# A change to a kernel

A Trainium2 kernel in raw Bass. Each change is traced through the code before it is run; then its result is given, and at the end why.

## The inputs

From the reference program:

~~~python
kernel_name = 'mk_sandwich_d1_jaxref_r4_ce00f2'
~~~

The reference program's inputs, by name, type and shape:

~~~text
L0_attn_x: float32 [8, 1024, 256]
L0_attn_norm_w: float32 [256]
L0_attn_in_proj_w: float32 [3080, 256]
L0_attn_conv_w: float32 [2560, 4]
L0_attn_conv_b: float32 [2560]
L0_attn_dt_bias: float32 [8]
L0_attn_A_log: float32 [8]
L0_attn_D_skip: float32 [8]
L0_attn_gnorm_w: float32 [512]
L0_attn_out_proj_w: float32 [256, 512]
L0_ffn_W_up: float32 [1024, 256]
L0_ffn_W_down: float32 [256, 1024]
L0_ffn_W_q: float32 [512, 256]
L0_ffn_keys: float32 [4, 64, 2, 64]
L0_ffn_down_embed: float32 [1024, 256]
L0_ffn_up_embed: float32 [1024, 256]
~~~

## The kernel

This version passes the check below. Parts that the changes do not touch are left out, as marked.

~~~python
from contextlib import ExitStack
import concourse.bass as bass
from concourse import mybir
P = 128
ALU = mybir.AluOpType
ACT = mybir.ActivationFunctionType
BF16 = mybir.dt.bfloat16
F32 = mybir.dt.float32
U32 = mybir.dt.uint32
AX_X = mybir.AxisListType.X
D = 256
DK = D // P
# ... lines 13 to 18 left out
TAPS = 4
CHUNK = 128
CH = 2
# ... lines 22 to 35 left out
EPS = 1e-5
# ... lines 37 to 39 left out
    def __init__(self, sem, per=1):
        self.sem, self.per = sem, per
    def at(self, group, k=0):
        return group * self.per + k + 1
def later(group):
    return not (isinstance(group, int) and group == 0)
# ... lines 46 to 48 left out
    def one(self):
        self.n += 1
        return 1
    def restart(self):
        self.n = 0
def sandwich(nc, x, in_wT, norm_w, conv_w, conv_b, dt_bias, A_log, D_skip, gnorm_w, out_wT,
# ... lines 55 to 59 left out
    with ExitStack() as ctx:
        def sb(name, shape, dt=F32):
            return ctx.enter_context(nc.sbuf_tensor(name, shape, dt))
        def sem(name):
            return ctx.enter_context(nc.semaphore(name))
        def sig(name, per=1):
            return Sig(sem(name), per)
        w_in = sb("w_in", [P, DK, PROJ])
        w_out = sb("w_out", [P, INNER // P, D])
        w_up = sb("w_up", [P, DK, FF])
        w_down = sb("w_down", [P, FT, D])
        w_de = sb("w_de", [P, DK, EXPERTS])
        w_ue = sb("w_ue", [P, ET, D])
# ... lines 73 to 86 left out
        half_neg = sb("half_neg", [P, 2 * CH])
        x_in = sb("x_in", [P, CH, D])
        x_res = sb("x_res", [P, CH, D])
        u = sb("u", [P, CH, D])
        hn = sb("hn", [P, CH, D])
# ... lines 92 to 119 left out
        mv2 = sb("mv2", [P, CH, 2])
# ... lines 121 to 127 left out
        ve3 = sb("ve3", [P, CH])
# ... lines 129 to 133 left out
        rs3 = sb("rs3", [P, CH])
# ... lines 135 to 147 left out
        v = sb("v", [P, CH, D])
        x1 = sb("x1", [P, CH, D])
        x1_late = sb("x1_late", [P, CH, D])
        h2T = sb("h2T", [P, DK, TOK])
        hid = sb("hid", [P, FT, TOK])
        sim = sb("sim", [P, CH, 2, RH, KEYS])
        s8 = sb("s8", [P, CH, 2, RH, TOP])
        i8 = sb("i8", [P, CH * RH, TOP], U32)
        i8b = sb("i8b", [P, CH * RH, TOP], BF16)
        ee = sb("ee", [P, CH * RH, XD + KEYS + 2 * TOP])
        prod = sb("prod", [P, CH * RH, NC])
        p8 = sb("p8", [P, CH * RH, TOP])
        chosen = sb("chosen", [P, CH * RH, NC])
        psel = sb("psel", [P, CH * RH, NC])
        den = sb("den", [P, CH * RH])
        rden = sb("rden", [P, CH, RH])
        cmask = sb("cmask", [P, CH * RH, TOP])
        clz = sb("clz", [P, CH, RH, NC])
        cls = sb("cls", [P, RH, NC])
        clsum = sb("clsum", [P, CH])
        last_a = sb("last_a", [P, 1])
        Em = sb("Em", [P, CH * RH, XD, KEYS])
        W = sb("W", [P, EXPERTS])
        WT = sb("WT", [P, ET, P])
        f = sb("f", [P, CH, D])
        fst = sb("fst", [P, CH, 6])
# ... lines 174 to 179 stand in the diff
        loaded_c = sem("loaded_c")
        loaded_in, loaded_out, loaded_w = sem("loaded_in"), sem("loaded_out"), sem("loaded_w")
        consts = sem("consts")
        folded = sem("folded")
        simw_ps, simw_sb = sem("simw_ps"), sem("simw_sb")
        x_loaded, xres_loaded = sem("x_loaded"), sem("xres_loaded")
        x_read = sig("x_read")
        stored = sem("stored")
        own_dve, own_act, own_pool = sem("own_dve"), sem("own_act"), sem("own_pool")
        arrived_dve, arrived_act, arrived_pool = sem("arrived_dve"), sem("arrived_act"), sem("arrived_pool")
        stats1, root1, u_done = sig("stats1"), sig("root1"), sig("u_done")
        hn_done, hT_ps, hT_sb = sig("hn_done"), sig("hT_ps"), sig("hT_sb")
        dt_ps, dt_sb, dt_abs, dte_done, da_done = (sig(n) for n in ("dt_ps", "dt_sb", "dt_abs", "dte_done", "da_done"))
        parts_done = sig("parts_done")
        cum_ps, cum_sb, cum_diff, ecum_done = (sig(n) for n in ("cum_ps", "cum_sb", "cum_diff", "ecum_done"))
        pair_ps, pair_begun = sig("pair_ps", PAIRS), sig("pair_begun", PAIRS)
        halo_taken, halo_kept, halo_summed = sig("halo_taken", PAIRS), sig("halo_kept"), sig("halo_summed")
        conv_done, silu_done = sig("conv_done", TILES), sig("silu_done", PAIRS)
        rows_ps, decay_done = sig("rows_ps", 2 * CH), sig("decay_done", 2 * CH)
        X_ps, X_sb, z_ps, z_done = sig("X_ps", CH), sig("X_sb", CH), sig("z_ps", CH), sig("z_done", CH)
        Bt_ps, Bt_sb = sig("Bt_ps", 2 * CH), sig("Bt_sb", 2 * CH)
        sc_ps, sL_done = sig("sc_ps", 2 * CH), sig("sL_done", 2 * CH)
        Yi_ps, Yi_read = sig("Yi_ps", CH), sig("Yi_read", CH)
        Xdt_done, Xw_done = sig("Xdt_done", CH), sig("Xw_done", CH)
        S_ps, H_scaled, H_done, H_kept = sig("S_ps", CH), sig("H_scaled", CH), sig("H_done", CH), sig("H_kept")
        bounds_done = sig("bounds_done")
        Yn_ps, Yn_read = sig("Yn_ps", CH), sig("Yn_read", CH)
        y_done, sq_done = sig("y_done", CH), sig("sq_done", CH)
        yT_ps, yT_sb = sig("yT_ps", CH), sig("yT_sb", CH)
        rooty, out_ps, out_read = sig("rooty"), sig("out_ps", CH), sig("out_read")
        stats3, root3, stats4, root4 = sig("stats3"), sig("root3"), sig("stats4"), sig("root4")
        h2_done, h2T_ps, h2T_sb, xres_read = sig("h2_done"), sig("h2T_ps"), sig("h2T_sb"), sig("xres_read")
        sim_ps, sim_sb = sig("sim_ps", CH), sig("sim_sb", CH)
        A_ps = sig("A_ps", CH)
        up_ps, up_done = sig("up_ps", FT // 2), sig("up_done", FT // 2)
        earg_done, ee_done, rden_done = sig("earg_done", CH), sig("ee_done"), sig("rden_done")
        E_done, P_done, Zs_done = (sig(n, CH * RH) for n in ("E_done", "P_done", "Zs_done"))
        Z_done = sig("Z_done", CH * RH)
        clz_done, cls_done = sig("clz_done", CH), sig("cls_done", CH)
        W_part, W_done = sig("W_part", CH * (RH - 1)), sig("W_done", CH)
        WT_ps, WT_sb = sig("WT_ps", 2 * CH), sig("WT_sb", 2 * CH)
# ... lines 221 to 226 stand in the diff
        def heads3(ap):
            return ap.rearrange("p (h d) -> p h d", h=HEADS)
        @block.sync
        def _(sp):
            sp.dma_start(x_in[:], xv[0]).then_inc(x_loaded, 16)
            sp.dma_start(nw[:], norm_w).then_inc(loaded_c, 16)
            sp.dma_start(gw[:], gnorm_w).then_inc(loaded_c, 16)
            sp.dma_start(cw[:], conv_w).then_inc(loaded_c, 16)
            sp.dma_start(cb[:], conv_b).then_inc(loaded_c, 16)
            sp.dma_start(head_c[:, 0, :], dt_bias).then_inc(loaded_c, 16)
            sp.dma_start(head_c[:, 1, :], A_log).then_inc(loaded_c, 16)
            sp.dma_start(head_c[:, 2, :], D_skip).then_inc(loaded_c, 16)
            sp.dma_start(hid[0:64, :, :], wq).then_inc(loaded_c, 16)
            sp.dma_start(xbcT[0:64, 0:2, :], keysT).then_inc(loaded_c, 16)
            sp.dma_start(w_in[:], in_wT).then_inc(loaded_in, 16)
            sp.dma_start(w_out[:], out_wT).then_inc(loaded_out, 16)
            sp.dma_start(w_up[:], upT).then_inc(loaded_w, 16)
            sp.dma_start(w_de[:], down_eT).then_inc(loaded_w, 16)
            sp.dma_start(w_down[:], downT).then_inc(loaded_w, 16)
            sp.dma_start(w_ue[:], up_e).then_inc(loaded_w, 16)
            def rows_of(g, more):
                if later(g):
                    sp.wait_ge(xres_read.sem, xres_read.at(g - 1))
                sp.dma_start(x_res[:], xv[g]).then_inc(xres_loaded, 16)
                if more:
                    sp.wait_ge(x_read.sem, x_read.at(g))
# ... lines 253 to 267 left out
        def _(pool):
# ... lines 269 to 281 left out
            nc.gpsimd.memset(half_neg[:], -0.5).then_inc(own_pool, own.one())
# ... lines 283 to 312 left out
            pool.sem_inc(consts, 1)
            pool.sem_clear(own_pool)
            own.restart()
            def mixer_norm(g):
                pool.wait_ge(stats1.sem, stats1.at(g))
                pool.sem_inc(arrived_pool, 1)
                nc.gpsimd.tensor_scalar(ve[:, 0:CH], mv1[:, :, 1], EPS, None, ALU.add).then_inc(own_pool, own.one())
                nc.gpsimd.tensor_scalar(ve[:, CH:], mv1[:, :, 1], 1.0 + EPS, EPS * EPS, ALU.mult, ALU.add)\
# ... lines 321 to 325 left out
                nc.gpsimd.tensor_tensor(rs12[:], ve[:], half_neg[:], ALU.pow).then_inc(own_pool, own.one())
                pool.sem_inc(arrived_pool, 1)
# ... lines 328 to 332 left out
            def mixer_halo(g):
# ... lines 334 to 341 left out
                nc.gpsimd.tensor_tensor(halo_sum[:, :, 0:2], halo_sum[:, :, 0:2], halo_part[:], ALU.add)\
# ... lines 343 to 347 left out
                nc.gpsimd.tensor_tensor(halo_sum[:, :, 0:1], halo_sum[:, :, 0:1], halo_part[:, :, 0:1], ALU.add)\
                    .then_inc(own_pool, own.one())
                pool.wait_ge(own_pool, own.n)
                nc.gpsimd.tensor_tensor(halo_sum[:], halo_sum[:], bc(cb[:], 2, TAPS - 1), ALU.add)\
                    .then_inc(halo_summed.sem, 1)
            def mixer_dt_abs(g):
                pool.wait_ge(dt_sb.sem, dt_sb.at(g))
                nc.gpsimd.tensor_tensor(dt0[:], dtp[:], bc(head_c[:, 0, :], 1, CH), ALU.add)\
# ... lines 356 to 359 left out
                nc.gpsimd.tensor_tensor(dt1[:], dt2[:], dt0[:], ALU.subtract).then_inc(dt_abs.sem, 1)
            def mixer_dt(g):
                pool.wait_ge(dte_done.sem, dte_done.at(g))
                pool.sem_inc(arrived_pool, 1)
                nc.gpsimd.tensor_scalar(dt1[:], dte[:], 2.0, None, ALU.add).then_inc(own_pool, own.one())
                pool.wait_ge(own_pool, own.n)
                nc.gpsimd.tensor_tensor(dts[:], dt1[:], minus1[:], ALU.pow).then_inc(own_pool, own.one())
# ... lines 367 to 371 left out
                nc.gpsimd.tensor_scalar(dta[:], dte2[:], 2.0 / 17, 2.0 / 15, ALU.mult, ALU.add)\
                    .then_inc(own_pool, own.one())
                for n in (13, 11, 9, 7, 5, 3, 1):
# ... lines 375 to 377 left out
                    nc.gpsimd.tensor_scalar(dta[:], dta[:], 2.0 / n, None, ALU.add).then_inc(own_pool, own.one())
# ... lines 379 to 384 left out
                nc.gpsimd.tensor_tensor(dts[:], dta[:], dt2[:], ALU.add).then_inc(own_pool, own.one())
# ... lines 386 to 392 left out
            def mixer_cum(g):
                pool.wait_ge(cum_sb.sem, cum_sb.at(g))
                nc.gpsimd.tensor_tensor(cum[:, 1], cum[:, 2], cum[:, 0], ALU.subtract).then_inc(own_pool, own.one())
# ... lines 396 to 398 left out
                pool.sem_inc(arrived_pool, 1)
                nc.gpsimd.tensor_scalar(ncum[:], cum[:, 0], -1.0, None, ALU.mult).then_inc(cum_diff.sem, 1)
            def mixer_parts(g):
                if later(g):
                    pool.wait_ge(rows_ps.sem, rows_ps.at(g - 1, 2 * CH - 1))
                pool.sem_inc(arrived_pool, 1)
# ... lines 405 to 409 left out
                nc.gpsimd.tensor_tensor(cum_rest[:], cum_rest[:], cumT[:], ALU.add).then_inc(own_pool, own.one())
# ... lines 411 to 416 left out
                nc.gpsimd.tensor_tensor(cum_parts[:], cum_rest[:], cumT[:], ALU.add).then_inc(parts_done.sem, 1)
            def mixer_keep(g):
# ... lines 419 to 422 left out
                pool.sem_inc(arrived_pool, 1)
                nc.gpsimd.tensor_scalar(H[:], H[:], keep[:, 0:1], keep[:, 1:2], ALU.min, ALU.max)\
                    .then_inc(H_kept.sem, 1)
            def mixer_scale(g, c):
                pool.wait_ge(X_sb.sem, X_sb.at(g, c))
                if c or later(g):
                    pool.wait_ge(Yn_ps.sem, Yn_ps.at(g, c - 1))
                pool.wait_ge(da_done.sem, da_done.at(g))
                nc.gpsimd.tensor_tensor(heads3(Xdt[:]), heads3(Xt[:]), bc(dts[:, c, :], 2, HD), ALU.mult)\
                    .then_inc(Xdt_done.sem, 1)
                pool.wait_ge(Xdt_done.sem, Xdt_done.at(g, c))
                pool.wait_ge(ecum_done.sem, ecum_done.at(g))
                if c or later(g):
                    pool.wait_ge(S_ps.sem, S_ps.at(g, c - 1))
                nc.gpsimd.tensor_tensor(heads3(Xw[:]), heads3(Xdt[:]), bc(ecum[:, 1, c, :], 2, HD), ALU.mult)\
                    .then_inc(Xw_done.sem, 1)
            def mixer_decay(g, c):
                if c == 0:
                    pool.wait_ge(H_kept.sem, H_kept.at(g))
                else:
                    pool.wait_ge(H_done.sem, H_done.at(g, c - 1))
                pool.wait_ge(ecum_done.sem, ecum_done.at(g))
                pool.wait_ge(Yi_ps.sem, Yi_ps.at(g, c))
                nc.gpsimd.tensor_tensor(heads3(H[:]), heads3(H[:]), bc(ecum[:, 2, c, :], 2, HD), ALU.mult)\
                    .then_inc(H_scaled.sem, 1)
            def mixer_root_y(g):
                pool.wait_ge(sq_done.sem, sq_done.at(g, CH - 1))
                pool.sem_inc(arrived_pool, 1)
                nc.gpsimd.tensor_scalar(vey[:], ssq[:], 1.0 / INNER, EPS, ALU.mult, ALU.add)\
# ... lines 452 to 463 stand in the diff
                    pool.wait_ge(h2_done.sem, h2_done.at(t - 1))
                pool.sem_inc(arrived_pool, 1)
                nc.gpsimd.tensor_scalar(ve4[:], mv3[:, :, 1], EPS, None, ALU.add).then_inc(own_pool, own.one())
                nc.gpsimd.tensor_scalar(neg_mean4[:], mv3[:, :, 0], -1.0, None, ALU.mult).then_inc(own_pool, own.one())
                pool.wait_ge(own_pool, own.n)
                nc.gpsimd.tensor_tensor(rs4[:], ve4[:], half_neg[:, 0:CH], ALU.pow).then_inc(own_pool, own.one())
                pool.wait_ge(own_pool, own.n)
                nc.gpsimd.tensor_tensor(shift4[:], rs4[:], neg_mean4[:], ALU.mult).then_inc(root4.sem, 1)
            def weigh(e, c, *heads):
                for h in heads:
                    k = c * RH + h
                    if h == 0:
                        pool.wait_ge(ee_done.sem, ee_done.at(e))
                    if h == 0 and c == 0:
                        pool.wait_ge(rden_done.sem, rden_done.at(e))
                    if later(e):
                        pool.wait_ge(W_part.sem, W_part.at(e - 1, c * (RH - 1) + max(h - 1, 0)))
                    nc.gpsimd.tensor_tensor(Em[:, k], bc(ee[:, k, 0:XD], 2, KEYS),
                                            bc(ee[:, k, XD:XD + KEYS], 1, XD), ALU.mult).then_inc(E_done.sem, 1)
            def collect(e, c, *heads):
                flat = [Em[:, c * RH + h].rearrange("p a b -> p (a b)") for h in range(RH)]
                for h in heads:
                    if h == 1:
                        pool.wait_ge(Zs_done.sem, Zs_done.at(e, c * RH))
                        if c or later(e):
                            pool.wait_ge(WT_ps.sem, WT_ps.at(e, 2 * (c - 1) + 1))
# ... lines 490 to 492 left out
                    nc.gpsimd.tensor_tensor(W[:], flat[0] if h == 1 else W[:], flat[h], ALU.add)\
                        .then_inc(W_part.sem, 1)
                    if h == RH - 1:
                        pool.wait_ge(cls_done.sem, cls_done.at(e, c))
                        pool.wait_ge(W_part.sem, W_part.at(e, c * (RH - 1) + RH - 2))
                        nc.gpsimd.tensor_tensor(W[:, EXPERTS - 1:], W[:, EXPERTS - 1:], clsum[:, c:c + 1], ALU.add)\
                            .then_inc(W_done.sem, 1)
            def do_group(g, e, f, n):
                a, b, c = g is not None, e is not None, f is not None
                if a:
                    mixer_dt_abs(g)
                if b:
                    tail_root4(e)
                if c:
                    collect(f, 0, 2, 3)
                if a:
                    mixer_dt(g)
                    mixer_keep(g)
                if c:
                    collect(f, 1, 1, 2, 3)
                if a:
                    mixer_cum(g)
                    mixer_parts(g)
                if n is not None:
                    mixer_norm(n)
                    mixer_halo(n)
                if a:
                    mixer_scale(g, 0)
                if b:
                    weigh(e, 0, 0)
                if a:
                    mixer_decay(g, 0)
                if b:
                    weigh(e, 0, 1, 2, 3)
# ... lines 527 to 533 stand in the diff
                    weigh(e, 1, 0, 1)
                if a:
                    mixer_root_y(g)
# ... lines 537 to 543 stand in the diff
                pool.sem_clear(own_pool)
                own.restart()
            mixer_norm(0)
            mixer_halo(0)
            do_group(0, None, None, 1)
            do_group(1, 0, None, 2)
            do_group(2, 1, 0, 3)
            with pool.Fori(3, NG - 1) as g:
                do_group(g, g - 1, g - 2, g + 1)
            do_group(NG - 1, NG - 2, NG - 3, None)
            do_group(None, NG - 1, NG - 2, None)
            do_group(None, None, NG - 1, None)
        @block.scalar
        def _(act):
            own = Steps()
            act.wait_ge(loaded_c, 16 * 9)
            nc.scalar.activation(neg_a[:], head_c[:, 1, :], ACT.Exp).then_inc(own_act, own.one())
            act.wait_ge(own_act, own.n)
            nc.scalar.mul(neg_a[:], neg_a[:], -1.0).then_inc(own_act, own.one())
            for k in range(DK):
                act.wait_ge(simw_ps, k + 1)
                nc.scalar.activation(w_sim[:, k, :], ring[k][:, :], ACT.Copy).then_inc(own_act, own.one())
            act.wait_ge(own_act, own.n)
            act.sem_inc(simw_sb, 1)
            act.wait_ge(own_act, own.n)
            act.sem_clear(own_act)
            own.restart()
            def mixer_norm(g, t):
# ... lines 572 to 576 left out
                for c in range(CH):
                    last = nc.scalar.activation(hn[:, c, :], x_in[:, c, :], ACT.Identity,
                                                scale=rs12[:, CH + c:CH + c + 1], bias=shift12[:, CH + c:CH + c + 1])
                last.then_inc(hn_done.sem, 1)
            def mixer_u(g):
# ... lines 582 to 584 left out
                for c in range(CH):
                    last = nc.scalar.activation(u[:, c, :], x_in[:, c, :], ACT.Identity,
                                                scale=rs12[:, c:c + 1], bias=shift12[:, c:c + 1])
                last.then_inc(u_done.sem, 1)
                act.wait_ge(u_done.sem, u_done.at(g))
                act.sem_inc(x_read.sem, 1)
            def mixer_hT(g):
# ... lines 592 to 594 left out
                nc.scalar.activation(hT[:], yb[:].rearrange("p (k t) -> p k t", k=DK), ACT.Copy)\
                    .then_inc(hT_sb.sem, 1)
            def mixer_dt(g):
# ... lines 598 to 600 left out
                nc.scalar.activation(dtp[:], yb[:, 0:CH * HEADS].rearrange("p (c h) -> p c h", c=CH), ACT.Copy)\
                    .then_inc(dt_sb.sem, 1)
            def mixer_dt_exp(g):
                act.wait_ge(dt_abs.sem, dt_abs.at(g))
                nc.scalar.activation(dte[:], dt1[:], ACT.Exp, scale=-1.0).then_inc(dte_done.sem, 1)
# ... lines 606 to 609 left out
            def mixer_pair(g, j):
# ... lines 611 to 615 left out
                nc.scalar.activation(halo[:, 2 * j:2 * j + 2, :],
                                     ps[:].rearrange("p (a t) -> p a t", a=2)[:, :, TOK - TAPS + 1:], ACT.Copy)\
# ... lines 618 to 620 left out
                for a in range(2):
                    t = 2 * j + a
                    last = nc.scalar.activation(acc[:, r, a], ps[:, a * TOK:(a + 1) * TOK], ACT.Identity,
                                                scale=cw[:, t, TAPS - 1:TAPS], bias=cb[:, t:t + 1])
                last.then_inc(pair_begun.sem, 1)
            def mixer_cum(g):
# ... lines 627 to 630 left out
                nc.scalar.activation(cum[:, 0:3:2],
                                     yb[:, 0:2 * CH * HEADS].rearrange("p (a c h) -> p a c h", a=2, c=CH), ACT.Copy)
                nc.scalar.activation(cumT[:], yb[:, P:2 * P], ACT.Copy).then_inc(cum_sb.sem, 1)
# ... lines 634 to 638 left out
            def mixer_decay(g, c):
                for q in range(2):
# ... lines 641 to 644 left out
                    for i in range(4):
                        h = 4 * q + i
                        last = nc.scalar.activation(Ldec[:, h, :], pairb[q][:, i * P:(i + 1) * P], ACT.Exp,
                                                    bias=ncum[:, c, h:h + 1])
                    last.then_inc(decay_done.sem, 1)
            def mixer_move(g, c):
# ... lines 651 to 653 left out
                nc.scalar.activation(Xt[:], ring[c][:], ACT.Copy).then_inc(X_sb.sem, 1)
            def mixer_B(g, c):
                for q in range(2):
# ... lines 657 to 659 left out
                    nc.scalar.activation(Btok[:, 4 * q:4 * q + 4, :],
                                         pairb[q][:].rearrange("p (h t) -> p h t", h=4), ACT.Copy)\
                        .then_inc(Bt_sb.sem, 1)
            def mixer_z(g, c):
                act.wait_ge(z_ps.sem, z_ps.at(g, c))
                if later(g):
                    act.wait_ge(sq_done.sem, sq_done.at(g - 1, c))
                nc.scalar.activation(zs[:, c], ring[c][:], ACT.Silu).then_inc(z_done.sem, 1)
            def mixer_square(g, c):
                act.wait_ge(y_done.sem, y_done.at(g, c))
                if c == 0 and later(g):
                    act.wait_ge(rooty.sem, rooty.at(g - 1))
                nc.scalar.activation(zs[:, c], yv[:, c], ACT.Square, accum_out=ssq[:, c:c + 1])\
                    .then_inc(sq_done.sem, 1)
            def mixer_yT(g, c):
                act.wait_ge(yT_ps.sem, yT_ps.at(g, c))
                if later(g):
                    act.wait_ge(out_ps.sem, out_ps.at(g - 1, c))
                nc.scalar.activation(yT[:, c], pairb[c][:], ACT.Copy).then_inc(yT_sb.sem, 1)
            def tail_norm(t, g):
                act.wait_ge(root4.sem, root4.at(t))
                act.wait_ge(hT_ps.sem, hT_ps.at(t if g is None else g))
                for c in range(CH):
                    last = nc.scalar.activation(hn[:, c, :], x1[:, c, :], ACT.Identity, scale=rs4[:, c:c + 1],
                                                bias=shift4[:, c:c + 1])
                last.then_inc(h2_done.sem, 1)
            def tail_keep(t):
# ... lines 687 to 693 stand in the diff
                    act.wait_ge(A_ps.sem, A_ps.at(t - 1, CH - 1))
                nc.scalar.activation(h2T[:], yb[:].rearrange("p (k t) -> p k t", k=DK), ACT.Copy)\
                    .then_inc(h2T_sb.sem, 1)
            def ffn_sim(e, c):
                act.wait_ge(sim_ps.sem, sim_ps.at(e, c))
                if later(e):
                    act.wait_ge(earg_done.sem, earg_done.at(e - 1, c))
                nc.scalar.activation(sim[:, c].rearrange("p a h k -> p (a h k)"), yb[:], ACT.Copy)\
                    .then_inc(sim_sb.sem, 1)
            def ffn_up(e, j):
                act.wait_ge(up_ps.sem, up_ps.at(e, j))
                if later(e):
                    act.wait_ge(down_ps.sem, down_ps.at(e - 1, CH - 1))
                nc.scalar.activation(hid[:, 2 * j:2 * j + 2, :], yb[:].rearrange("p (a t) -> p a t", a=2), ACT.Silu)\
                    .then_inc(up_done.sem, 1)
            def ffn_exp(e):
                act.wait_ge(earg_done.sem, earg_done.at(e, CH - 1))
                nc.scalar.activation(ee[:], ee[:], ACT.Exp).then_inc(ee_done.sem, 1)
            def ffn_experts(e, c, *heads):
                if 0 in heads:
                    act.wait_ge(clz_done.sem, clz_done.at(e, c))
                    if c or later(e):
                        act.wait_ge(cls_done.sem, cls_done.at(e, c - 1))
                    if later(e):
                        act.wait_ge(W_done.sem, W_done.at(e - 1, c))
                    nc.scalar.activation(cls[:], clz[:, c], ACT.Silu, accum_out=clsum[:, c:c + 1])\
                        .then_inc(cls_done.sem, 1)
                for h in heads:
                    act.wait_ge(Z_done.sem, Z_done.at(e, c * RH + h))
                    flat = Em[:, c * RH + h].rearrange("p a b -> p (a b)")
                    nc.scalar.activation(flat, flat, ACT.Silu, scale=rden[:, c, h:h + 1]).then_inc(Zs_done.sem, 1)
            def ffn_WT(e, c):
                for q in range(2):
                    act.wait_ge(WT_ps.sem, WT_ps.at(e, 2 * c + q))
                    if c:
                        act.wait_ge(out_part.sem, out_part.at(e))
                    elif later(e):
                        act.wait_ge(f_ps.sem, f_ps.at(e - 1))
# ... lines 732 to 742 stand in the diff
                    for j in js:
                        if a:
                            if j >= 2:
                                silu(g, j - 2)
                            mixer_pair(g, j)
                pairs(0, 1)
                if a:
                    mixer_dt(g)
                pairs(2)
                if a:
                    mixer_u(g)
                if b:
                    tail_norm(e, g)
                pairs(3)
                if b:
                    tail_h2T(e)
                if a:
                    mixer_dt_exp(g)
                    mixer_z(g, 0)
                    mixer_z(g, 1)
                if b:
                    ffn_sim(e, 0)
                if c:
                    ffn_experts(f, 1, 0)
                pairs(4)
                if b:
                    ffn_sim(e, 1)
                if c:
                    ffn_experts(f, 1, 1)
                pairs(5)
                if c:
                    ffn_experts(f, 1, 2)
# ... lines 775 to 779 left out
                if c:
                    ffn_experts(f, 1, 3)
                if b:
                    ffn_up(e, 1)
                pairs(7)
                if a:
                    mixer_cum(g)
                pairs(8)
                if b:
                    ffn_up(e, 2)
                pairs(9)
                if b:
                    ffn_up(e, 3)
                if a:
                    silu(g, PAIRS - 2)
                    silu(g, PAIRS - 1)
                    mixer_move(g, 0)
                if c:
                    ffn_WT(f, 1)
                if b:
                    ffn_exp(e)
                if a:
                    mixer_exp(g)
                    mixer_decay(g, 0)
                if n is not None:
                    mixer_norm(n, e)
                if a:
                    mixer_B(g, 0)
                if n is not None:
                    mixer_hT(n)
# ... lines 810 to 817 stand in the diff
                if b:
                    tail_keep(e)
# ... lines 820 to 825 stand in the diff
                    mixer_yT(g, 1)
                    mixer_square(g, 1)
                if b:
                    ffn_experts(e, 0, 2, 3)
            mixer_norm(0, None)
            mixer_hT(0)
            do_group(0, None, None, 1)
            do_group(1, 0, None, 2)
            do_group(2, 1, 0, 3)
            with act.Fori(3, NG - 1) as g:
                do_group(g, g - 1, g - 2, g + 1)
            do_group(NG - 1, NG - 2, NG - 3, None)
            do_group(None, NG - 1, NG - 2, None)
            do_group(None, None, NG - 1, None)
        @block.vector
        def _(dve):
            own = Steps()
            V = nc.vector
            dve.wait_ge(loaded_c, 16 * 9)
            dve.wait_ge(loaded_in, 16)
            for k in range(DK):
                last = V.tensor_scalar(w_in[:, k, :], w_in[:, k, :], nw[:, k:k + 1], None, ALU.mult)
                last.then_inc(own_dve, own.one())
            dve.wait_ge(own_dve, own.n)
            dve.sem_inc(folded, 1)
            dve.wait_ge(consts, 1)
            dve.wait_ge(own_dve, own.n)
            dve.sem_clear(own_dve)
            own.restart()
            def mixer_stats(g):
                dve.wait_ge(x_loaded, 16 * (g + 1))
                if later(g):
                    dve.wait_ge(root1.sem, root1.at(g - 1))
                for c in range(CH):
                    V.bn_stats(lnst[:, c, :], x_in[:, c, :]).then_inc(own_dve, own.one())
# ... lines 861 to 873 left out
            def mixer_conv(g, j):
# ... lines 875 to 880 left out
                for a in range(2):
                    t = 2 * j + a
                    V.scalar_tensor_tensor(acc[:, r, a, 0:TAPS - 1], ps[:, a * TOK:a * TOK + TAPS - 1],
                                           cw[:, t, TAPS - 1:TAPS], halo_sum[:, t, :], ALU.mult, ALU.add)\
                        .then_inc(own_dve, own.one())
                before = [0, 0]
                for k in range(TAPS - 1):
                    ahead = TAPS - 1 - k
                    for a in range(2):
# ... lines 890 to 892 left out
                        ins = V.scalar_tensor_tensor(acc[:, r, a, ahead:], ps[:, a * TOK:(a + 1) * TOK - ahead],
                                                     cw[:, t, k:k + 1], acc[:, r, a, ahead:], ALU.mult, ALU.add)
# ... lines 895 to 914 left out
            def mixer_step(g, c):
                dve.wait_ge(H_scaled.sem, H_scaled.at(g, c))
                dve.wait_ge(S_ps.sem, S_ps.at(g, c))
                V.tensor_tensor(H[:], H[:], ring[c][:], ALU.add).then_inc(H_done.sem, 1)
            def mixer_gate(g, c):
                dve.wait_ge(Yi_read.sem, Yi_read.at(g, c))
                dve.wait_ge(Yn_ps.sem, Yn_ps.at(g, c))
                V.tensor_tensor(yv[:, c], yv[:, c], yb[:], ALU.add).then_inc(Yn_read.sem, 1)
                dve.wait_ge(Yn_read.sem, Yn_read.at(g, c))
                dve.wait_ge(z_done.sem, z_done.at(g, c))
                V.tensor_tensor(yv[:, c], yv[:, c], zs[:, c], ALU.mult).then_inc(y_done.sem, 1)
            def tail_sum(t):
                dve.wait_ge(rooty.sem, rooty.at(t))
                dve.wait_ge(u_done.sem, u_done.at(t))
                dve.wait_ge(out_ps.sem, out_ps.at(t, CH - 1))
                if later(t):
                    dve.wait_ge(xres_read.sem, xres_read.at(t - 1))
                for c in range(CH):
                    last = V.scalar_tensor_tensor(v[:, c, :], pairb[0][:, c * D:(c + 1) * D], rsy[:, c:c + 1],
                                                  u[:, c, :], ALU.mult, ALU.add)
                last.then_inc(out_read.sem, 1)
                dve.wait_ge(out_read.sem, out_read.at(t))
                for c in range(CH):
                    V.bn_stats(sumst[:, c, :], v[:, c, :]).then_inc(own_dve, own.one())
                dve.wait_ge(own_dve, own.n)
                for c in range(CH):
                    last = V.bn_aggr(mv2[:, c, :], sumst[:, c, :])
# ... lines 942 to 956 stand in the diff
                dve.wait_ge(own_dve, own.n)
                for c in range(CH):
                    last = V.bn_aggr(mv3[:, c, :], resst[:, c, :])
                last.then_inc(stats4.sem, 1)
            def ffn_best(e, c):
                dve.wait_ge(sim_sb.sem, sim_sb.at(e, c))
                dve.sem_inc(arrived_dve, 1)
                for s in range(2):
                    for h in range(RH):
                        V.max(s8[:, c, s, h, :], sim[:, c, s, h, :]).then_inc(own_dve, own.one())
                dve.wait_ge(own_dve, own.n)
                for h in range(RH):
                    V.max_index(i8[:, c * RH + h, :], s8[:, c, 0, h, :], sim[:, c, 0, h, :])\
                        .then_inc(own_dve, own.one())
                rows = ee[:, c * RH:(c + 1) * RH]
                if c == 0 and later(e):
                    dve.wait_ge(E_done.sem, E_done.at(e - 1, CH * RH - 1))
                V.tensor_tensor(rows[:, :, 0:XD], sim[:, c, 0, :, 0:XD], bc(s8[:, c, 0, :, 0], 2, XD),
                                ALU.subtract).then_inc(own_dve, own.one())
                for s in range(2):
                    at = XD + KEYS + s * TOP
                    V.tensor_tensor(rows[:, :, at:at + TOP], s8[:, c, s], bc(s8[:, c, s, :, 0], 2, TOP),
                                    ALU.subtract).then_inc(own_dve, own.one())
                V.tensor_tensor(rows[:, :, XD:XD + KEYS], sim[:, c, 1], bc(s8[:, c, 1, :, 0], 2, KEYS),
                                ALU.subtract).then_inc(earg_done.sem, 1)
                if c == CH - 1:
# ... lines 983 to 986 left out
            def ffn_choose(e):
# ... lines 988 to 1004 left out
                V.tensor_reduce(den[:], psel[:], AX_X, ALU.add).then_inc(own_dve, own.one())
# ... lines 1006 to 1009 left out
                at = 0
                for first, rows, n in CAND:
                    V.tensor_tensor(masked[:, :, at:at + rows * n].rearrange("p h (r n) -> p h r n", n=n),
                                    psel[:, :, at:at + rows * n].rearrange("p h (r n) -> p h r n", n=n),
                                    bc(cmask[:, :, first:first + rows], 3, n), ALU.mult).then_inc(own_dve, own.one())
                    at += rows * n
                dve.wait_ge(own_dve, divisor)
                V.reciprocal(rden[:].rearrange("p c h -> p (c h)"), den[:]).then_inc(rden_done.sem, 1)
            def ffn_last(e, c):
                dve.wait_ge(A_ps.sem, A_ps.at(e, c))
                dve.wait_ge(rden_done.sem, rden_done.at(e))
                V.tensor_copy(last_a[:], fA[:, EXPERTS - 1:]).then_inc(own_dve, own.one())
                dve.wait_ge(own_dve, own.n)
                V.scalar_tensor_tensor(clz[:, c], clz[:, c], last_a[:, 0:1], bc(rden[:, c], 2, NC),
                                       ALU.mult, ALU.mult).then_inc(clz_done.sem, 1)
            def ffn_mask(e, c, *heads):
                for h in heads:
                    k = c * RH + h
                    flat = Em[:, k].rearrange("p a b -> p (a b)")
                    dve.wait_ge(E_done.sem, E_done.at(e, k))
                    V.scalar_tensor_tensor(flat, flat, p8[:, k, TOP - 1:TOP], flat, ALU.is_ge, ALU.mult)\
                        .then_inc(P_done.sem, 1)
            def ffn_times(e, c, *heads):
                for h in heads:
                    k = c * RH + h
                    flat = Em[:, k].rearrange("p a b -> p (a b)")
# ... lines 1036 to 1054 stand in the diff
                a, b, c = g is not None, e is not None, f is not None
                def conv(*js):
                    for j in js:
                        if a:
                            mixer_conv(g, j)
                conv(0)
                if b:
                    tail_residual(e)
                conv(1)
                if c:
                    ffn_last(f, 1)
                    ffn_mask(f, 1, 0)
                conv(2, 3)
                if c:
                    ffn_times(f, 1, 0)
                    for h in range(1, RH):
                        ffn_mask(f, 1, h)
                        ffn_times(f, 1, h)
                conv(4, 5, 6)
                if b:
                    ffn_best(e, 0)
                conv(7, 8, 9)
                if b:
                    ffn_best(e, 1)
                if n is not None:
                    mixer_stats(n)
# ... lines 1081 to 1126 left out
            dve.sem_inc(folded, 1)
# ... lines 1128 to 1136 left out
        def _(pe):
# ... lines 1138 to 1291 left out
            def mixer_out(g, c):
                pe.wait_ge(folded, 2)
                pe.wait_ge(yT_sb.sem, yT_sb.at(g, c))
                for i in range(INNER // P):
                    last = mm(pairb[0][:, c * D:(c + 1) * D], yT[:, c, i * P:(i + 1) * P], w_out[:, i, :],
# ... lines 1297 to 1351 left out
            def ffn_down(e, c):
                if c == 0:
                    pe.wait_ge(up_done.sem, up_done.at(e, FT // 2 - 1))
                    if later(e):
                        pe.wait_ge(f_sb.sem, f_sb.at(e - 1))
                    mm(f0[:], zero_b[:], mask_b[:].rearrange("p h t -> p (h t)"), start=True, stop=False)
                for i in range(FT):
                    last = mm(f0[:, c * D:(c + 1) * D], hid[:, i, c * P:(c + 1) * P], w_down[:, i, :],
                              start=False, stop=False)
                last.then_inc(down_ps.sem, 1)
            def ffn_out(e, c):
                for q in range(2):
                    pe.wait_ge(WT_sb.sem, WT_sb.at(e, 2 * c + q))
                    for i in range(4):
                        last = mm(f0[:, c * D:(c + 1) * D], WT[:, 4 * q + i, :], w_ue[:, 4 * q + i, :], start=False,
                                  stop=c == CH - 1 and q == 1 and i == 3)
                last.then_inc(out_part.sem if c == 0 else f_ps.sem, 1)
            def do_group(g, e, f, n):
# ... lines 1370 to 1404 left out
                if c:
                    ffn_out(f, 0)
# ... lines 1407 to 1422 left out
                if c:
                    ffn_out(f, 1)
# ... lines 1425 to 1454 left out
def layouts(i):
# ... lines 1456 to 1461 left out
    return dict(
        x=i["attn_x"].reshape(-1, D),
# ... lines 1464 to 1474 left out
        wq=np.ascontiguousarray(i["ffn_W_q"].reshape(2 * RH, 64, D).transpose(1, 0, 2)),
# ... lines 1476 to 1492 left out
~~~

## The check

Each version is built for the chip and then run in the instruction-level simulator with its race detector on. The run must end, and the outputs must be finite and agree with the reference within bounds. A version can fail by a data race, a semaphore race, a deadlock, NaN or inf, wrong values, a read of memory that it has not written, or a refusal by the build. The simulator fills memory that was never written with NaN and refuses most reads of bytes that still belong to an earlier tile.

## Change 1, to the kernel above

~~~diff
--- before.py
+++ after.py
@@ -174,6 +174,10 @@
         mvf = sb("mvf", [P, CH, 2])
         vf = sb("vf", [P, CH])
         rsf = sb("rsf", [P, CH])
+        neg3 = sb("neg3", [P, CH])
+        shift3 = sb("shift3", [P, CH])
+        negf = sb("negf", [P, CH])
+        shiftf = sb("shiftf", [P, CH])
         banks = [ctx.enter_context(nc.psum_tensor(f"bank{i}", [P, 512], F32)) for i in range(6)]
         ring, pairb, yb, f0 = banks[0:2], banks[2:4], banks[4], banks[5]
         fA = ctx.enter_context(nc.psum_tensor("products", [P, EXPERTS], F32))
@@ -221,6 +225,7 @@
         out_part, f_ps, f_sb, x1_kept = sig("out_part"), sig("f_ps"), sig("f_sb"), sig("x1_kept")
         down_ps = sig("down_ps", CH)
         statsf, rootf, o_done = sig("statsf"), sig("rootf"), sig("o_done")
+        shifted3 = sig("shifted3")
         block = ctx.enter_context(nc.Block())
         def bc(ap, axis, n):
             return ap.unsqueeze(axis).to_broadcast([*ap.shape[:axis], n, *ap.shape[axis:]])
@@ -452,12 +457,27 @@
                     .then_inc(own_pool, own.one())
                 pool.wait_ge(own_pool, own.n)
                 nc.gpsimd.tensor_tensor(rsy[:], vey[:], half_neg[:, 0:CH], ALU.pow).then_inc(rooty.sem, 1)
-            def tail_root(t, stats, mv, scratch, dst, done):
-                pool.wait_ge(stats.sem, stats.at(t))
+            def tail_root3(t):
+                pool.wait_ge(stats3.sem, stats3.at(t))
                 pool.sem_inc(arrived_pool, 1)
-                nc.gpsimd.tensor_scalar(scratch[:], mv[:, :, 1], EPS, None, ALU.add).then_inc(own_pool, own.one())
-                pool.wait_ge(own_pool, own.n)
-                nc.gpsimd.tensor_tensor(dst[:], scratch[:], half_neg[:, 0:CH], ALU.pow).then_inc(done.sem, 1)
+                nc.gpsimd.tensor_scalar(ve3[:], mv2[:, :, 1], EPS, None, ALU.add).then_inc(own_pool, own.one())
+                pool.wait_ge(own_pool, own.n)
+                nc.gpsimd.tensor_tensor(rs3[:], ve3[:], half_neg[:, 0:CH], ALU.pow).then_inc(root3.sem, 1)
+                nc.gpsimd.tensor_scalar(neg3[:], mv2[:, :, 0], -1.0, None, ALU.mult).then_inc(own_pool, own.one())
+                pool.wait_ge(own_pool, own.n)
+                pool.wait_ge(root3.sem, root3.at(t))
+                if later(t):
+                    pool.wait_ge(x1_kept.sem, x1_kept.at(t - 1))
+                nc.gpsimd.tensor_tensor(shift3[:], neg3[:], rs3[:], ALU.mult).then_inc(shifted3.sem, 1)
+            def ffn_root(e):
+                pool.wait_ge(statsf.sem, statsf.at(e))
+                pool.sem_inc(arrived_pool, 1)
+                nc.gpsimd.tensor_scalar(vf[:], mvf[:, :, 1], EPS, None, ALU.add).then_inc(own_pool, own.one())
+                nc.gpsimd.tensor_scalar(negf[:], mvf[:, :, 0], -1.0, None, ALU.mult).then_inc(own_pool, own.one())
+                pool.wait_ge(own_pool, own.n)
+                nc.gpsimd.tensor_tensor(rsf[:], vf[:], half_neg[:, 0:CH], ALU.pow).then_inc(own_pool, own.one())
+                pool.wait_ge(own_pool, own.n)
+                nc.gpsimd.tensor_tensor(shiftf[:], negf[:], rsf[:], ALU.mult).then_inc(rootf.sem, 1)
             def tail_root4(t):
                 pool.wait_ge(stats4.sem, stats4.at(t))
                 if later(t):
@@ -527,7 +547,7 @@
                 if a:
                     mixer_scale(g, 1)
                 if c:
-                    tail_root(f, statsf, mvf, vf, rsf, rootf)
+                    ffn_root(f)
                 if a:
                     mixer_decay(g, 1)
                 if b:
@@ -537,7 +557,7 @@
                 if b:
                     collect(e, 0, 1)
                 if a:
-                    tail_root(g, stats3, mv2, ve3, rs3, root3)
+                    tail_root3(g)
                 if b:
                     weigh(e, 1, 2, 3)
                 pool.wait_ge(own_pool, own.n)
@@ -687,7 +707,10 @@
                 act.wait_ge(xres_read.sem, xres_read.at(t))
                 if later(t):
                     act.wait_ge(o_done.sem, o_done.at(t - 1))
-                nc.scalar.activation(x1_late[:], x1[:], ACT.Copy).then_inc(x1_kept.sem, 1)
+                act.wait_ge(shifted3.sem, shifted3.at(t))
+                for c in range(CH):
+                    last = nc.scalar.activation(x1_late[:, c, :], x1[:, c, :], ACT.Identity, bias=shift3[:, c:c + 1])
+                last.then_inc(x1_kept.sem, 1)
             def tail_h2T(t):
                 act.wait_ge(h2T_ps.sem, h2T_ps.at(t))
                 if later(t):
@@ -732,11 +755,15 @@
                     nc.scalar.activation(WT[:, 4 * q:4 * q + 4, :],
                                          pairb[q][:].rearrange("p (h t) -> p h t", h=4), ACT.Copy)\
                         .then_inc(WT_sb.sem, 1)
-            def ffn_out(e):
+            def ffn_norm(e):
                 act.wait_ge(f_ps.sem, f_ps.at(e))
+                act.wait_ge(rootf.sem, rootf.at(e))
                 if later(e):
                     act.wait_ge(stored, 16 * e)
-                nc.scalar.activation(f[:], f0[:].rearrange("p (c d) -> p c d", c=CH), ACT.Copy).then_inc(f_sb.sem, 1)
+                for c in range(CH):
+                    last = nc.scalar.activation(f[:, c, :], f0[:, c * D:(c + 1) * D], ACT.Identity,
+                                                scale=rsf[:, c:c + 1], bias=shiftf[:, c:c + 1])
+                last.then_inc(f_sb.sem, 1)
             def do_group(g, e, f, n):
                 a, b, c = g is not None, e is not None, f is not None
                 def pairs(*js):
@@ -810,8 +837,6 @@
                 if a:
                     mixer_move(g, 1)
                     mixer_decay(g, 1)
-                if c:
-                    ffn_out(f)
                 if a:
                     mixer_B(g, 1)
                     mixer_square(g, 0)
@@ -820,6 +845,8 @@
                     ffn_experts(e, 0, 0)
                 if a:
                     mixer_yT(g, 0)
+                if c:
+                    ffn_norm(f)
                 if b:
                     ffn_experts(e, 0, 1)
                 if a:
@@ -942,15 +969,14 @@
                 last.then_inc(stats3.sem, 1)
             def tail_residual(t):
                 dve.wait_ge(root3.sem, root3.at(t))
-                for c in range(CH):
-                    V.tensor_scalar(v[:, c, :], v[:, c, :], mv2[:, c, 0:1], rs3[:, c:c + 1],
-                                    ALU.subtract, ALU.mult).then_inc(own_dve, own.one())
-                dve.wait_ge(own_dve, own.n)
                 dve.wait_ge(xres_loaded, 16 * (t + 1))
                 if later(t):
                     dve.wait_ge(x1_kept.sem, x1_kept.at(t - 1))
                     dve.wait_ge(h2_done.sem, h2_done.at(t - 1))
-                V.tensor_tensor(x1[:], v[:], x_res[:], ALU.add).then_inc(xres_read.sem, 1)
+                for c in range(CH):
+                    last = V.scalar_tensor_tensor(x1[:, c, :], v[:, c, :], rs3[:, c:c + 1], x_res[:, c, :],
+                                                  ALU.mult, ALU.add)
+                last.then_inc(xres_read.sem, 1)
                 dve.wait_ge(xres_read.sem, xres_read.at(t))
                 for c in range(CH):
                     V.bn_stats(resst[:, c, :], x1[:, c, :]).then_inc(own_dve, own.one())
@@ -1036,19 +1062,15 @@
                     dve.wait_ge(P_done.sem, P_done.at(e, k))
                     V.tensor_tensor(flat, flat, fA[:], ALU.mult).then_inc(Z_done.sem, 1)
             def ffn_stats(e):
-                dve.wait_ge(f_sb.sem, f_sb.at(e))
-                for c in range(CH):
-                    V.bn_stats(fst[:, c, :], f[:, c, :]).then_inc(own_dve, own.one())
+                dve.wait_ge(f_ps.sem, f_ps.at(e))
+                for c in range(CH):
+                    V.bn_stats(fst[:, c, :], f0[:, c * D:(c + 1) * D]).then_inc(own_dve, own.one())
                 dve.wait_ge(own_dve, own.n)
                 for c in range(CH):
                     last = V.bn_aggr(mvf[:, c, :], fst[:, c, :])
                 last.then_inc(statsf.sem, 1)
             def ffn_store(e):
-                dve.wait_ge(rootf.sem, rootf.at(e))
-                for c in range(CH):
-                    V.tensor_scalar(f[:, c, :], f[:, c, :], mvf[:, c, 0:1], rsf[:, c:c + 1],
-                                    ALU.subtract, ALU.mult).then_inc(own_dve, own.one())
-                dve.wait_ge(own_dve, own.n)
+                dve.wait_ge(f_sb.sem, f_sb.at(e))
                 dve.wait_ge(x1_kept.sem, x1_kept.at(e))
                 V.tensor_tensor(f[:], f[:], x1_late[:], ALU.add).then_inc(o_done.sem, 1)
             def do_group(g, e, f, n):
~~~

### Trace

1. The hunks in order.
- Four SBUF tiles of [P, 2] F32 are added: `neg3`, `shift3`, `negf`, `shiftf`. They take 8 bytes of data each per partition.
- One semaphore is added, `shifted3`, with per=1.
- Pool: `tail_root` is split into `tail_root3` (ve3, rs3, neg3, shift3; root3, shifted3) and `ffn_root` (vf, negf, rsf, shiftf; rootf). The two calls are renamed in place.
- ACT: `tail_keep` gains a wait on shifted3 and writes x1_late as x1 plus a bias.
- ACT: `ffn_out` becomes `ffn_norm`, which waits on rootf, reads bank f0, writes f and increments f_sb. Its call moves from after `mixer_decay(g, 1)` to after `mixer_yT(g, 0)`.
- DVE: `tail_residual` drops the in-place normalisation of v and forms x1 = v*rs3 + x_res.
- DVE: `ffn_stats` reads f0 after f_ps. `ffn_store` waits on f_sb instead of rootf and only adds x1_late.

2. Arithmetic of the tail. The old x1 was (v - mean)*rs + x_res. The new x1 lacks -mean*rs, one constant per token row. Does that spoil h2? The stats mv3 come from the same shifted x1, and `tail_norm` computes x1*rs4 + shift4 with shift4 = -mean4*rs4. A row constant drops out of both the mean subtraction and the variance. x1_late restores it through shift3 = neg3*rs3 = -mean*rs. The values agree up to rounding.

3. Arithmetic of the FFN. `ffn_norm` computes f0*rsf + shiftf with shiftf = -mean*rsf, and `ffn_store` adds x1_late. The result equals the old (f - mean)*rs + x1_late.

4. Pool ordering inside the new functions. In `tail_root3`, ve3 is followed by `wait_ge(own_pool, own.n)`, then rs3 increments root3. neg3 increments own_pool and is waited on, and `root3.at(t)` is waited on before shift3 reads rs3. `ffn_root` waits after vf and negf, and again after rsf. Each local read-after-write therefore has a completion wait. The group end still waits on own_pool before the clear.

5. Reuse of mv2. neg3 now reads mv2 after root3 has been issued. Could DVE overwrite mv2 for t+1 first? `tail_sum(t+1)` waits on `rooty.at(t+1)`. Pool increments that in a later `mixer_root_y`, after it has passed the own_pool wait behind neg3, so the read is closed. For shift3, the write for t waits on `x1_kept.at(t - 1)`, by which time the ACT reads of t-1 are over.

6. Bank f0. DVE bn_stats reads it after f_ps. ACT reads it after rootf, and that chain runs f_ps, bn_stats, own_dve, statsf, Pool, rootf. PE's next write in `ffn_down` waits on `f_sb.at(e - 1)`, incremented by the ACT read. No two engines overlap on the bank. A VectorE or ScalarE read of PSUM in fp32 is legal by the PSUM page of the Trainium skill. The bias and scale operands are [P, 1] F32 tiles, also legal.

7. The moved call. Does anything on ACT between the old place and the new place need what f_sb now gates? ACT's printed order in `do_group(g, e, f, n)` after the change is:
- `mixer_move(g, 1)`, `mixer_decay(g, 1)`
- `mixer_B(g, 1)`, `mixer_square(g, 0)`
- `if b: tail_keep(e)`, then `ffn_experts(e, 0, 0)`
- `mixer_yT(g, 0)`
- `if c: ffn_norm(f)`
- `ffn_experts(e, 0, 1)`, and so on.

`tail_keep(t)` begins with `xres_read.at(t)`, then `if later(t): act.wait_ge(o_done.sem, o_done.at(t - 1))`. That second wait protects x1_late, which the store of the previous group still reads. With e = g-1 and f = g-2, t - 1 equals f, so the call waits for `o_done.at(f)`.

8. Who increments o_done? The printed increment is the last line of `ffn_store(e)`: `V.tensor_tensor(f[:], f[:], x1_late[:], ALU.add).then_inc(o_done.sem, 1)`. Its first wait is now `dve.wait_ge(f_sb.sem, f_sb.at(e))`. f_sb is incremented by `last.then_inc(f_sb.sem, 1)` in `ffn_norm`, which stands after `tail_keep(e)` in the same ACT stream.

9. First trips with numbers, using `at(group, k)` = group*1 + 0 + 1.
- `do_group(0, None, None, 1)`: b and c are false, so neither function runs.
- `do_group(1, 0, None, 2)`: `tail_keep(0)` has later(0) false and skips the o_done wait. It waits on shifted3 >= 1, supplied by `tail_root3(0)` in Pool's group 0. That passes. f is None, so `ffn_norm` is not called and f_sb stays 0.
- `do_group(2, 1, 0, 3)`: `tail_keep(1)` has later(1) true and waits on o_done >= 1. o_done is 0. `ffn_store(0)` needs f_sb >= 1, and f_sb is 0 until ACT runs `ffn_norm(0)`, several instructions behind this wait. ACT waits for DVE, and DVE waits for ACT.

10. Could an earlier value let either wait pass? No printed line increments o_done outside `ffn_store` or f_sb outside `ffn_norm`. The old code avoided the cycle twice over: `ffn_out(f)` stood before `tail_keep(e)` on ACT, and `ffn_store` waited on rootf, with no dependence on any later ACT work. The hidden DVE order for `ffn_store` does not matter, since the wait on f_sb sits inside the function wherever it is called.

11. A middle trip, g = 5: `tail_keep(4)` would wait on o_done >= 4, which is `ffn_store(3)`, needing f_sb >= 4 from `ffn_norm(3)` behind it. The shape is the same. A last trip is never reached. Pool would also stop at `tail_root3(2)`, whose shift waits on `x1_kept.at(1)` from the blocked `tail_keep(1)`.

12. Weighing. The arithmetic, the bank sharing and the new tiles close. The ACT/DVE cycle through o_done and f_sb depends on no timing and is met in the third group, before the first output can be stored. The placement of `ffn_down` on PE relative to the yT matmuls is in left-out lines and is not needed. The forecast is a hang.

Verdict before the run: it deadlocks (chance of passing: 3 in 100).

### Result

The version deadlocked.

~~~text
DeadlockException: Deadlock detected!
simulate(): machine quiescent with 21 timeline(s) still parked — deadlock:
  Core 0: ACT waits for DVE, DVE waits for ACT.
  The program has branches, so an instruction said to be still to come may never run.
  Core 0: ACT is stuck at I-1805 (EventSemaphore, just before kernel.py:712): o_done (Sem202) is 0 and must be >= 1. DVE I-3387 (TensorTensor, kernel.py:1075) would add 1, but comes 1 instruction after I-3386, where DVE is stuck; 4 more instructions would add to it.
  Core 0: DVE is stuck at I-3386 (EventSemaphore, just before kernel.py:1075): f_sb (Sem197) is 0 and must be >= 1. ACT I-1820 (Activation, kernel.py:764) would add 1, but comes 11 instructions after I-1805, where ACT is stuck; 4 more instructions would add to it.
  Core 0: PE is stuck at I-5231 (Matmult, kernel.py:1318): yT_sb (Sem165) is 4 and must be >= 5. ACT I-1816 (Activation, kernel.py:698) would add 1, but comes 8 instructions after I-1805, where ACT is stuck; 5 more instructions would add to it.
  Core 0: SP is stuck at I-6223 (FusedRegOps, just before kernel.py:261): o_done (Sem202) is 0 and must be >= 1. DVE I-3387 (TensorTensor, kernel.py:1075) would add 1, but comes 1 instruction after
~~~

## Trying a fix

Step 9 found this: ACT line 712 is the wait for o_done >= 1 in `tail_keep(1)`, and DVE needs f_sb >= 1 before line 1075, yet `ffn_norm(0)` at line 764 follows on ACT. `ffn_norm(f)` must precede `tail_keep(e)` and the expert waits. The message is cut at SP.

~~~diff
--- before.py
+++ after.py
@@ -841,4 +841,6 @@
                     mixer_B(g, 1)
                     mixer_square(g, 0)
+                if c:
+                    ffn_norm(f)
                 if b:
                     tail_keep(e)
@@ -846,6 +848,4 @@
                 if a:
                     mixer_yT(g, 0)
-                if c:
-                    ffn_norm(f)
                 if b:
                     ffn_experts(e, 0, 1)
~~~

ACT had passed `mixer_square(2, 0)`, so `mixer_gate(2, 0)` precedes `ffn_store(0)` on DVE. PE stood in `mixer_out(2, 0)` with f_sb at 0, so `ffn_down(1, 0)` comes later and cannot block the new place. The wait on rootf was already implied there through o_done. No space or count changes. The risk is a race or a left-out order that the early stop hid. Chance of passing: 86 in 100.

The patched version passed the check.

The pass confirms that the cycle is gone; the patched version was not run on a chip. The patch cures the fault and drops no wait, but gives up the place of `ffn_norm(f)` behind `mixer_yT(g, 0)`. Moving `tail_keep(e)` behind `ffn_norm(f)` would also break this cycle. "and the expert waits" is unsupported as a must: the message shows only `tail_keep`, and where DVE runs `ffn_store(f)` relative to the work that the expert waits need is in left-out lines. "ACT line 712 is the wait" is false: the wait stands just before line 712.

## Why change 1 failed

The deciding rule comes from the code and the message: an engine's stream does not pass its own unmet wait, so an increment behind that wait cannot help to satisfy it. Before the change, `ffn_out(f)` stood ahead of `tail_keep(e)` on ACT, and that place alone protected the o_done wait. A chip would hang too, since each engine has its own instruction stream and the cycle needs no timing; not run.

The trace in hindsight. The forecast was right; steps 7 to 9 decided it. Step 10 is false in "avoided the cycle twice over": old `ffn_stats` waited on `f_sb.at(e)`, so rootf also depended on ACT's f_sb, and only the place of `ffn_out(f)` protected the kernel. Step 11 is false in "Pool would also stop at `tail_root3(2)`": `mixer_root_y(2)` comes earlier and needs sq_done.at(2, 1) = 6, incremented by `mixer_square(g, 1)` behind ACT's stop. Neither touches the finding. The patched version keeps the arithmetic and f0 sharing of steps 2, 3 and 6, which supports those closures in the simulator.

To carry over. When a producer is moved later on an in-order engine, follow each wait between the old and new places back through the other engines to see whether it needs the moved producer. Include the waits under `later(...)`, from the first group where they apply.
